# A change to a kernel

A Trainium2 kernel in raw Bass. Each change is traced through the code before it is run; then its result is given, and at the end why.

## The inputs

The reference program's inputs, by name, type and shape:

~~~text
L0_attn_hidden_states: float32 [4, 1024, 256]
L0_attn_Wq: float32 [256, 256]
L0_attn_Wk: float32 [256, 128]
L0_attn_Wv: float32 [256, 128]
L0_attn_Wo: float32 [256, 256]
L0_ffn_w1: float32 [1024, 256]
L0_ffn_b1: float32 [1024]
L0_ffn_w2: float32 [256, 1024]
L0_ffn_b2: float32 [256]
~~~

## The kernel

This version passes the check below. Parts that the changes do not touch are left out, as marked.

~~~python
from contextlib import ExitStack
import concourse.bass as bass
from concourse import mybir
F32 = mybir.dt.float32
F32R = mybir.dt.float32r
BF16 = mybir.dt.bfloat16
I32 = mybir.dt.int32
ALU = mybir.AluOpType
ACT = mybir.ActivationFunctionType
AX_X = mybir.AxisListType.X
RMAX = bass.bass_isa.ReduceOp.max
P = 128
# ... lines 13 to 19 left out
TC = CH // P
def kernel_program(nc, x, Wq, Wk, Wv, Wo, w1, b1, w2, b2, out):
    B, S, D = x.shape
    F = w1.shape[0]
    T = S // P
    NC = S // CH
    KD = D // P
    FT = F // P
    H, HD = 16, D // 16
    KVH = Wk.shape[1] // HD
    REP = H // KVH
    QT = H * HD // P
    HT = P // HD
    NQ = 4
# ... lines 34 to 39 left out
    VW = HD + 1
    assert (KD, QT, NC, T, KVH * HD) == (2, 2, 2, 8, P)
    STEPS = [(c, g, kb) for c in range(NC) for g in range(H // NQ) for kb in range(TC * (c + 1))]
    NSTEP = len(STEPS)
    NG = NC * H // NQ
    GROUP_END = [max(i for i, (c, g, _) in enumerate(STEPS) if c * (H // NQ) + g == n) for n in range(NG)]
    C1 = GROUP_END[H // NQ - 1] + 1
    NHID = 3
# ... lines 48 to 59 left out
    with ExitStack() as ctx:
# ... lines 61 to 68 left out
        before = sb("before", [P, P], BF16)
        after = sb("after", [P, P], BF16)
# ... lines 71 to 83 left out
        xn = sb("xn", [P, T, D])
# ... lines 85 to 97 left out
        def link(eng, chain, counter):
            def f(ins):
                counter[0] += 1
                ins.then_inc(chain, 1)
# ... lines 102 to 123 left out
        def set_up():
            with ExitStack() as own:
                def tile(name, shape, dt=F32):
                    return own.enter_context(nc.sbuf_tensor("s_" + name, shape, dt))
# ... lines 128 to 140 left out
                with nc.Block(no_gpsimd_drain=True) as block:
# ... lines 142 to 150 left out
                    def _(act):
# ... lines 152 to 155 left out
                        act.dma_start(xn[:, :, :], x[0].rearrange("(t p) d -> p t d", p=P)).then_inc(x_in, 16)
                        act.wait_ge(wqkv_in, 48)
                        for src, (hi, _) in w_columns():
                            act.activation(hi, src, ACT.Copy).then_inc(w_first, 1)
# ... lines 160 to 195 left out
                    def _(dve):
                        lk = link(dve, set_dve, [0])
                        for n, (nat, s) in enumerate(((w1_nat, w1_in), (w2_nat, w2_in))):
# ... lines 199 to 201 left out
                            dve.tensor_reduce(wsum[:, n, T:T + 1], wsum[:, n, 0:T], AX_X, ALU.add).then_inc(wabs_done, 1)
# ... lines 203 to 213 left out
                        def ternary(n, nat):
                            flat = nat[:, :, :].rearrange("p a n -> p (a n)")
                            lk(dve.tensor_scalar(w_tmp[:, :], flat, thr[:, n, 1:2], None, ALU.is_le))
                            ins = dve.scalar_tensor_tensor(flat, flat, thr[:, n, 0:1], w_tmp[:, :], ALU.is_ge, ALU.subtract)
                            ins.then_inc(wabs_done, 1)
# ... lines 219 to 225 left out
                        dve.tensor_reduce(bound[:, 6:8], gram[:, :].rearrange("p (m n) -> p m n", n=P), AX_X, ALU.add).then_inc(gram_sum_done, 1)
# ... lines 227 to 269 left out
        def general_path():
# ... lines 271 to 289 left out
            with ExitStack() as own:
                def tile(name, shape, dt=F32):
                    return own.enter_context(nc.sbuf_tensor("g_" + name, shape, dt))
# ... lines 293 to 298 left out
                v_sb = tile("v_sb", [P, T, KVH * VW + 32 - VW])
# ... lines 300 to 308 left out
                mean_row = tile("mean_row", [P, D])
# ... lines 310 to 322 left out
                score_row = rden_bc[:, :, :].rearrange("p a n -> p (a n)")
# ... lines 324 to 350 left out
                def row_maxima():
# ... lines 352 to 357 left out
                    with nc.Block(no_gpsimd_drain=True) as block:
                        @block.sync
                        def _(sp):
                            for i in range(NPART):
                                for g in range(H // NQ):
                                    sp.dma_start(q_stack[i * HD:(i + 1) * HD, g * NQ:(g + 1) * NQ, CH:S],
                                                 q_parts[half_rows(g), g // QT, QPART[i], CH:S]).then_inc(stack_in[1], 16)
# ... lines 365 to 385 left out
                    with nc.Fori(0, T) as t:
                        with nc.Block(no_gpsimd_drain=True) as block:
# ... lines 388 to 399 left out
                            def _(dve):
# ... lines 401 to 405 left out
                                for h in range(H):
                                    dve.wait_ge(sc_done, h + 1)
                                    ps = sc_ps[:, 2 * (h % 2):2 * (h % 2) + 2, :].rearrange("p a n -> p (a n)")
                                    dve.tensor_tensor(masked, ps, mask, ALU.add).then_inc(masked_done, 1)
# ... lines 410 to 418 left out
                            def _(act):
                                act.wait_ge(max_row_done, 1)
                                act.activation(parts[:, 0, :], aux_ps[0:H, 0, 0:P], ACT.Copy).then_inc(aux_first, 1)
# ... lines 422 to 430 left out
                DOTS_AT, RANK_AT = 6, 19
                LN_AT = 5
                def jobs_of(main, prep, prev):
# ... lines 434 to 444 left out
                    if prep:
                        s = C1 if main else 0
                        s1 = C1 if main else -7
                        at = (s, s, s + 1, s + 2) if main else (1, 2, 3, 4)
# ... lines 449 to 462 left out
                def turn(b, main, prep, prev, x_next):
# ... lines 464 to 485 left out
                    with nc.Block(no_gpsimd_drain=True) as block:
                        @block.sync
                        def _(sp):
                            def stack_q(c):
                                cs = slice(c * CH, (c + 1) * CH)
                                for i in range(NPART):
                                    for g in range(H // NQ):
                                        sp.dma_start(q_stack[i * HD:(i + 1) * HD, g * NQ:(g + 1) * NQ, cs],
                                                     q_parts[half_rows(g), g // QT, QPART[i], cs]).then_inc(stack_in[c], 16)
                            def stack_k():
                                for i in range(NPART):
                                    for g in range(H // NQ):
                                        sp.dma_start(k_stack[i * HD:(i + 1) * HD, 2 * g:2 * g + 2, :],
                                                     k_parts[g * 2 * HD:(g + 1) * 2 * HD, KPART[i], :]).then_inc(kstack_in, 16)
                            def att_group(n):
                                c, g = n // (H // NQ), n % (H // NQ)
                                sp.wait_ge(att_out, n + 1)
                                if g == 0 and (c == 1 or prev):
                                    sp.wait_ge(aux_done, 1 + [i for i, j in enumerate(jobs) if j[1] == "out_proj"][n_prev - 1 + c * TC])
                                h = g * NQ
                                for q in range(NQ):
                                    row = (h % HT + q) * HD
                                    sp.dma_start(attT[row:row + HD, h // HT, :], att_raw[32 * q:32 * q + HD, :]).then_inc(att_in, 16)
                                sp.dma_start(den[h * TC:(h + NQ) * TC, :], att_raw[HD:P:32, :]).then_inc(att_in, 16)
                            def spread_rden(n):
                                sp.wait_ge(rden_done, n + 1)
                                for m in norms[n][1]:
                                    for s in range(TC):
                                        src = rden[m * HT * TC + s:(m + 1) * HT * TC:TC, :]
                                        sp.dma_start(rden_bc[:, m, s * P:(s + 1) * P],
                                                     src.unsqueeze(1).to_broadcast([HT, HD, P])).then_inc(rden_in, 16)
                            if main:
# ... lines 518 to 524 left out
                                if prep:
                                    sp.dma_start(xn[:, :, :], x_next.rearrange("(t p) d -> p t d", p=P)).then_inc(x_in, 16)
# ... lines 527 to 537 left out
                                sp.dma_start(xn[:, 0:x_end, :], xb[:, 0:x_end, :]).then_inc(xres_in, 16)
# ... lines 539 to 546 left out
                                sp.dma_start(ob[:, 0:TC, :], xn[:, 0:TC, :]).then_inc(y_out, 16)
# ... lines 548 to 552 left out
                                if prep:
                                    sp.wait_ge(att_in, 16 * (NQ + 1) * NG)
                                else:
                                    spread_rden(own + 2)
                                    for t in range(TC, T, 2):
                                        sp.wait_ge(y_done, n_prev + t + 2)
                                        sp.dma_start(ob[:, t:t + 2, :], xn[:, t:t + 2, :]).then_inc(y_out, 16)
                                sp.wait_ge(y_out, 16 * (prev + 1 + (0 if prep else TC // 2)))
                            else:
                                sp.wait_ge(q_split, QT * NC)
                                stack_k()
                                stack_q(0)
                            if prep:
                                sp.wait_ge(hid_split_pool, (1 + main) * FT // 2)
# ... lines 567 to 569 left out
                        def _(pe):
                            def job(n, kind, *a):
# ... lines 572 to 581 left out
                                elif kind == "ffn_down":
                                    t, half = a
                                    if t >= TC:
                                        pe.wait_ge(hid_split, FT // 2)
                                        pe.wait_ge(hid_split_pool, FT // 2)
# ... lines 587 to 598 left out
                                elif kind == "transpose":
                                    k, c = a
                                    pe.wait_ge(xn_done, TC * (c + 1))
# ... lines 602 to 617 left out
                                elif kind == "mean_row":
                                    pe.wait_ge(xn_done, T)
# ... lines 620 to 679 left out
                        def _(act):
                            def job(n, kind, *a):
# ... lines 682 to 691 left out
                                elif kind == "transpose" and not main:
                                    k, c = a
                                    act.wait_ge(aux_done, n + 1)
                                    act.activation(xT_hi[:, k, c * CH:(c + 1) * CH], ps, ACT.Copy).then_inc(aux_first, 1)
                                elif kind in ("k_proj", "q_proj"):
# ... lines 697 to 701 left out
                                    act.activation(dst, ps, ACT.Copy).then_inc(aux_first, 1)
# ... lines 703 to 709 left out
                                elif kind == "score_row":
                                    act.wait_ge(aux_done, n + 1)
                                    act.activation(score_row[:, a[0] * CH:(a[0] + 1) * CH], ps, ACT.Copy).then_inc(row_done, 1)
# ... lines 713 to 750 left out
                        def _(pool):
                            def residual(t, u):
# ... lines 753 to 758 left out
                                pool.tensor_tensor(x_tile, x_tile, gate[:, t % TC, :], ALU.add).then_inc(y_done, 1)
# ... lines 760 to 769 left out
                        def _(dve):
# ... lines 771 to 779 left out
                            def job(n, kind, *a):
                                bank, before_it = bank_of[n]
                                ps = aux_ps[:, bank, :]
                                if kind == "ffn_up":
# ... lines 784 to 786 left out
                                    ins = dve.tensor_copy(h_hi[:, f, :], whole)
                                    if u % 2:
                                        ins.then_inc(hi_done, 1)
# ... lines 790 to 792 left out
                                elif kind == "ffn_down" and a[1]:
# ... lines 794 to 797 left out
                                    dve.tensor_tensor(gate[:, t % TC, :], ps[:, 0:D], b2_bc[:, :], ALU.add).then_inc(z_done, 1)
# ... lines 799 to 819 left out
                                elif kind in ("k_proj", "q_proj"):
# ... lines 821 to 825 left out
                                    ins = dve.tensor_tensor(resid[:, :], ps, part[0], ALU.subtract)
                                    ins.then_inc(aux_free[bank], 1)
                                    dve.wait_ge(aux_free[bank], before_it + 1)
                                    lk(dve.tensor_copy(part[1], resid[:, :]))
                                    ins = dve.tensor_tensor(part[2], resid[:, :], part[1], ALU.subtract)
                                    if kind == "q_proj":
                                        ins.then_inc(q_split, 1)
                                        dve.wait_ge(q_split, 1 + QT * c + a[0])
                                    else:
                                        lk(ins)
                                elif kind == "mean_row":
                                    dve.wait_ge(aux_done, n + 1)
                                    dve.tensor_scalar(mean_row[:, :], ps[:, 0:D], 1.0 / S, None, ALU.mult).then_inc(aux_free[bank], 1)
# ... lines 839 to 843 left out
                            def normalise_x(t):
                                for k in (t, t + 1):
                                    dve.tensor_scalar(xn[:, k, :], xn[:, k, :], mv[:, k, 0:1], rstd[:, k:k + 1], ALU.subtract, ALU.mult).then_inc(xn_done, 1)
                                dve.wait_ge(xn_done, t + 2)
# ... lines 848 to 856 left out
                            def token_scores():
# ... lines 858 to 867 left out
                                dve.tensor_tensor(score[:, :], score[:, :], score_t[:, :], ALU.add).then_inc(score_done, 1)
                            def rank(t):
# ... lines 870 to 872 left out
                                own, at = score[:, t:t + 1], slice(t * P, (t + 1) * P)
# ... lines 874 to 906 left out
                            for i in range(last_step + 1 if not main else NSTEP + LAG):
# ... lines 908 to 931 left out
                                if prep:
# ... lines 933 to 937 left out
                                    if S1 + RANK_AT <= i < S1 + RANK_AT + T:
                                        rank(i - S1 - RANK_AT)
                            if main:
                                for j in jobs_at(NSTEP + LAG - 0.5, 999):
                                    if j[1] == "out_proj" and j[2] == TC:
# ... lines 943 to 950 left out
                with nc.Fori(1, B - 1) as b:
                    turn(b, True, True, True, x[b + 1])
                turn(B - 1, True, False, True, None)
        (f_dve_chain, f_pool_chain, aux_done, aux_free0, aux_free1, xn_done, xsum_done, xT_first, xT_done, qk_first, q_split, k_split,
         v_init, v_done, far_done, dots_done, score_done, row_done, lm_done, sc_done, exp_done, tri_done, local_done, pv_done,
         att_out, att_in, rden_done, rden_in, attT_done, hi_done, lo_dve, lo_pool, z_done, gate_done, prod_done, y_done, xres_in, y_out,
         x_next_in, q_in0, q_in1, q_in2, k_in0, k_in1, k_in2, k_in3) = named(
            "f_dve_chain f_pool_chain aux_done aux_free0 aux_free1 xn_done xsum_done xT_first xT_done qk_first q_split k_split "
            "v_init v_done far_done dots_done score_done row_done lm_done sc_done exp_done tri_done local_done pv_done "
# ... lines 960 to 962 left out
        def fast_path():
            with ExitStack() as own:
                def tile(name, shape, dt=F32):
                    return own.enter_context(nc.sbuf_tensor("f_" + name, shape, dt))
                VP = KVH * VW + 32 - VW
                xT_hi = tile("xT_hi", [P, KD, S], F32R)
                xT_lo = tile("xT_lo", [P, KD, S], F32R)
                q_parts = tile("q_parts", [P, QT, 3, S], BF16)
                k_parts = tile("k_parts", [P, 3, S], BF16)
                q_stack = tile("q_stack", [P, QSLOTS, NQ, CH], BF16)
                k_stack = tile("k_stack", [P, KVH, S], BF16)
                v_sb = tile("v_sb", [P, 2, T, VP])
# ... lines 975 to 979 left out
                h_hi = tile("h_hi", [P, FT, CH], F32R)
                h_lo = tile("h_lo", [P, FT, CH], F32R)
                gate = tile("gate", [P, TC, D])
                x_res = tile("x_res", [P, TC, D])
                mean_row = tile("mean_row", [P, D])
                xsum = mean_row
                att_raw = tile("att_raw", [P, CH])
                attT = tile("attT", [P, QT, CH])
                den = tile("den", [P, P])
                rden_bc = tile("rden_bc", [P, QT, CH])
# ... lines 990 to 996 left out
                lm_pad = tile("lm_pad", [P, T + 2], BF16)
                score_row = rden_bc[:, :, :].rearrange("p a n -> p (a n)")
                junk = resid[:, :].bitcast(BF16)
                TOTAL = B * NSTEP
                PRE, TAIL = 24, 12
                GROUPS = H // NQ
# ... lines 1003 to 1037 stand in the diff
                    first_job[j[1:]] = n
                def jobs_at(lo, hi):
                    return [(n,) + j[1:] for n, j in enumerate(jobs) if lo <= j[0] < hi]
                bank_of, used = [], [0, 0]
                for j in jobs:
                    if j[1] == "ffn_down" and j[4]:
                        bank_of.append(bank_of[first_job[j[1:4] + (0,)]])
# ... lines 1045 to 1049 left out
                for b in range(B):
                    for c in range(NC):
                        o, chunk = b * NSTEP, b * NC + c
                        if chunk < B * NC - 1:
                            norms.append((chunk, (0, 1), GROUPS * (chunk + 1), o + RECIP_AT[c], o + SPREAD_AT[c], o + HEADS_AT[c]))
                        else:
                            e = GEND[GROUPS * chunk + 1]
                            norms.append((chunk, (0,), GROUPS * chunk + 2, e + 5, e + 6, e + 8))
                            norms.append((chunk, (1,), GROUPS * (chunk + 1), TOTAL + 3, TOTAL + 4, TOTAL + 5))
                spread_by = [16 * TC * sum(len(n[1]) for n in norms[:i + 1]) for i in range(len(norms))]
# ... lines 1060 to 1066 stand in the diff
                with nc.Block(no_gpsimd_drain=True) as block:
                    @block.sync
                    def _(sp):
                        def fill_q(n):
                            b, c, g = n // NG, n % NG // GROUPS, n % GROUPS
                            m = g // QT
                            if n >= QSLOTS:
                                sp.wait_ge(sc_done, 2 * (GEND[n - QSLOTS] + 1))
                            sp.wait_ge(q_split, QT * NC * b + QT * c + m + 1)
                            for i in range(NPART):
                                src = q_parts[half_rows(g), m, QPART[i], c * CH:(c + 1) * CH]
                                sp.dma_start(q_stack[i * HD:(i + 1) * HD, n % QSLOTS, :, :], src).then_inc(q_in[n % QSLOTS], 16)
                        def fill_k(b, g):
                            if b:
                                sp.wait_ge(sc_done, 2 * (GEND[(b - 1) * NG + GROUPS + g] + 1))
                            sp.wait_ge(k_split, NC * (b + 1))
                            for i in range(NPART):
                                src = k_parts[g * 2 * HD:(g + 1) * 2 * HD, KPART[i], :]
                                sp.dma_start(k_stack[i * HD:(i + 1) * HD, 2 * g:2 * g + 2, :], src).then_inc(k_in[g], 16)
                        def att_group(n):
                            chunk, g = n // GROUPS, n % GROUPS
                            sp.wait_ge(att_out, n + 1)
                            if g == 0 and chunk:
                                sp.wait_ge(aux_done, first_job[("out_proj", (chunk - 1) // NC, (chunk - 1) % NC * TC + TC - 1)] + 1)
                            h = g * NQ
                            for q in range(NQ):
                                row = (h % HT + q) * HD
                                sp.dma_start(attT[row:row + HD, h // HT, :], att_raw[32 * q:32 * q + HD, :]).then_inc(att_in, 16)
                            sp.dma_start(den[h * TC:(h + NQ) * TC, :], att_raw[HD:P:32, :]).then_inc(att_in, 16)
                        def spread_rden(i):
                            sp.wait_ge(rden_done, i + 1)
                            for m in norms[i][1]:
                                for q in range(TC):
                                    src = den[m * HT * TC + q:(m + 1) * HT * TC:TC, :]
                                    sp.dma_start(rden_bc[:, m, q * P:(q + 1) * P],
                                                 src.unsqueeze(1).to_broadcast([HT, HD, P])).then_inc(rden_in, 16)
                        stored = 0
                        for s in range(-PRE, TOTAL + TAIL):
                            b, i = s // NSTEP, s % NSTEP
                            if s == -14:
                                for g in range(GROUPS):
                                    fill_k(0, g)
                                    if g < QSLOTS:
                                        fill_q(g)
                            for n in range(B * NG):
# ... lines 1112 to 1119 stand in the diff
                                sp.wait_ge(xsum_done, b + 1)
                                sp.dma_start(xn[:, :, :], x[b + 1].rearrange("(t p) d -> p t d", p=P)).then_inc(x_next_in, 16)
                            for n in range(B * NG):
                                if GEND[n] + 3 == s:
                                    att_group(n)
                            for n, (_, _, _, _, at, _) in enumerate(norms):
                                if at == s:
                                    spread_rden(n)
                            for q in range(B * NC):
                                bq, c = q // NC, q % NC
                                if bq * NSTEP + XRES_AT[c] == s:
                                    sp.wait_ge(y_out, 16 * q)
                                    sp.dma_start(x_res[:, :, :], x[bq].rearrange("(t p) d -> p t d", p=P)[:, c * TC:(c + 1) * TC, :]).then_inc(xres_in, 16)
                                if q < B * NC - 1 and bq * NSTEP + STORE_AT[c] == s:
                                    sp.wait_ge(y_done, TC * (q + 1))
                                    sp.dma_start(out[bq].rearrange("(t p) d -> p t d", p=P)[:, c * TC:(c + 1) * TC, :], x_res[:, :, :]).then_inc(y_out, 16)
                        for t in range(TC):
                            sp.wait_ge(y_done, B * T - TC + t + 1)
                            sp.dma_start(out[B - 1].rearrange("(t p) d -> p t d", p=P)[:, TC + t, :], x_res[:, t, :]).then_inc(y_out, 16)
                        sp.wait_ge(y_out, 16 * (B * NC - 1 + TC))
                    @block.tensor
                    def _(pe):
                        def job(n, kind, b, *a):
                            bank, before_it = bank_of[n]
                            ps = aux_ps[:, bank, :]
                            if before_it and not (kind == "ffn_down" and a[1]):
                                pe.wait_ge(aux_free[bank], before_it)
                            if kind == "ffn_up":
# ... lines 1148 to 1154 left out
                            elif kind == "ffn_down":
                                t, half = a
                                q, chunk = t % TC, b * NC + t // TC
                                for lo in lo_done:
                                    pe.wait_ge(lo, (FT * chunk + (half + 1) * FT // 2) // 2)
                                for f in range(half * FT // 2, (half + 1) * FT // 2):
                                    for part in (h_hi, h_lo):
                                        last = pe.matmul(ps[:, 0:D], part[:, f, q * P:(q + 1) * P], w2T[:, f, :],
                                                         start=(f == 0 and part is h_hi), stop=(f == FT - 1 and part is h_lo))
                            elif kind == "out_proj":
# ... lines 1165 to 1170 left out
                            elif kind == "transpose":
                                k, c = a
                                pe.wait_ge(xn_done, T * b + TC * (c + 1))
                                for q in range(TC):
                                    last = pe.transpose(ps[:, q * P:(q + 1) * P], xn[:, c * TC + q, k * P:(k + 1) * P], ident[:, :])
                            elif kind in ("k_proj", "q_proj"):
                                m, c = a if kind == "q_proj" else (QT, a[0])
                                pe.wait_ge(xT_done, KD * NC * b + KD * (c + 1))
                                ws, xs = slice(m * P, (m + 1) * P), slice(c * CH, (c + 1) * CH)
                                mms = [(w, xp, k) for k in range(KD) for w, xp in ((wqkv_hi, xT_hi), (wqkv_hi, xT_lo), (wqkv_lo, xT_hi))]
                                for i, (w, xp, k) in enumerate(mms):
# ... lines 1182 to 1189 stand in the diff
                                                         start=(i == 0), stop=(i == len(mms) - 1))
                            elif kind == "mean_row":
                                pe.wait_ge(xsum_done, b + 1)
                                last = pe.matmul(ps[:, 0:D], ones[:, :], xsum[:, :], start=True, stop=True)
                            elif kind == "score_row":
                                pe.wait_ge(score_done, b + 1)
# ... lines 1196 to 1198 left out
                            elif kind == "dilate":
# ... lines 1200 to 1216 left out
                        def values(s):
# ... lines 1218 to 1229 left out
                            ends = [(v_sb[:, b % 2], lo, end), (v_far, end, CH)]
                            for w, first, stop in ends:
                                if first == stop:
                                    continue
                                for q in range(NQ):
                                    j = (g * NQ + q) // REP
                                    last = pe.matmul(att_ps[32 * q:32 * q + 32, n % 2, first:stop], w[:, kb, j * VW:j * VW + 32],
# ... lines 1237 to 1239 left out
                        for s in range(-PRE, TOTAL + TAIL):
                            for j in jobs_at(s - 0.5, s):
                                job(*j)
                            if 0 <= s < TOTAL:
# ... lines 1244 to 1248 left out
                            if 0 <= s < TOTAL and s % 2:
                                scores(s, 1)
                            if s % 2 and 3 <= s < TOTAL + 3:
# ... lines 1252 to 1254 left out
                    def _(act):
                        def job(n, kind, b, *a):
                            bank, before_it = bank_of[n]
                            ps = aux_ps[:, bank, :]
                            if kind == "ffn_up":
                                c, f = a
                                u = (b * NC + c) * FT + f
# ... lines 1262 to 1265 left out
                            elif kind == "transpose" and not b:
                                k, c = a
                                act.wait_ge(aux_done, n + 1)
                                act.activation(xT_hi[:, k, c * CH:(c + 1) * CH], ps, ACT.Copy).then_inc(xT_first, 1)
                            elif kind in ("k_proj", "q_proj"):
# ... lines 1271 to 1273 left out
                                if kind == "k_proj":
                                    dst = k_parts[:, 0, cs]
                                    if b and c == 0:
                                        for g in range(GROUPS):
                                            act.wait_ge(k_in[g], 16 * NPART * b)
                                else:
                                    dst = q_parts[:, a[0], 0, cs]
                                    if b:
                                        for r in range(HT // NQ):
                                            last_fill = (b - 1) * NG + c * GROUPS + a[0] * HT // NQ + r
                                            act.wait_ge(q_in[last_fill % QSLOTS], 16 * NPART * (last_fill // QSLOTS + 1))
                                act.activation(dst, ps, ACT.Copy).then_inc(qk_first, 1)
                            elif kind == "v_proj":
# ... lines 1287 to 1298 stand in the diff
                                if a[0] == 0 and b:
                                    act.wait_ge(attT_done, norm_of(NC * (b - 1), 0) + 1)
                                act.activation(score_row[:, a[0] * CH:(a[0] + 1) * CH], ps, ACT.Copy).then_inc(row_done, 1)
                                act.wait_ge(row_done, 2 * b + a[0] + 1)
                                act.sem_inc(aux_free[bank], 1)
                        def gates(chunk):
                            act.wait_ge(z_done, TC * (chunk + 1))
                            act.activation(gate[:, :, :], gate[:, :, :], ACT.Silu).then_inc(gate_done, 1)
                        def exps(s, u):
# ... lines 1308 to 1312 left out
                            act.activation(probs[:, s % NPROB, us, lo:CH], sc_ps[:, us, lo:CH], ACT.Exp,
                                           bias=shift[:, 0:1], scale=HD ** -0.5).then_inc(exp_done, 1)
                        for s in range(-PRE, TOTAL + TAIL):
# ... lines 1316 to 1319 left out
                            if 0 <= s < TOTAL:
# ... lines 1321 to 1323 left out
                            for j in jobs_at(s, s + 0.5):
                                job(*j)
                            if 0 <= s < TOTAL and s % 2:
                                exps(s, 1)
                    @block.gpsimd
                    def _(pool):
                        lk = link(pool, f_pool_chain, [0])
# ... lines 1331 to 1346 stand in the diff
                            pool.tensor_tensor(x_res[:, t % TC, :], x_res[:, t % TC, :], gate[:, t % TC, :], ALU.add).then_inc(y_done, 1)
                        def split_rest(b, c, f):
                            u = (b * NC + c) * FT + f
                            pool.wait_ge(hi_done, u // 2 + 1)
                            pool.tensor_tensor(h_lo[:, f, :], hid[:, u % NHID, :], h_hi[:, f, :].bitcast(F32),
                                               ALU.subtract).then_inc(lo_done[1], 1)
                        def causal(s):
# ... lines 1354 to 1358 left out
                                               pattern=[[0, NQ], [1, P]], channel_multiplier=-1).then_inc(tri_done, 1)
                        for s in range(-PRE, TOTAL + TAIL):
                            for when in (jobs_at(s - 0.5, s), jobs_at(s, s + 0.5)):
                                for _, kind, b, *a in when:
                                    if kind == "out_proj":
                                        residual(b, *a)
# ... lines 1365 to 1381 stand in the diff
                            for t in range(T - 1):
                                dve.tensor_scalar(near[:, t, :], before[:, :], landmark[:, t:t + 1], None, ALU.max)
                            dve.tensor_tensor(v_far[:, :, :], v_sb[:, b % 2], landmark[:, :].unsqueeze(2).to_broadcast([P, T, VP]),
                                              ALU.mult).then_inc(far_done, 1)
                            dve.wait_ge(far_done, b + 1)
                        def local(s):
# ... lines 1388 to 1393 left out
                        def job(n, kind, b, *a):
                            bank, before_it = bank_of[n]
                            ps = aux_ps[:, bank, :]
                            if kind == "ffn_up":
                                c, f = a
                                u = (b * NC + c) * FT + f
                                dve.wait_ge(aux_free[bank], before_it + 1)
                                ins = dve.tensor_copy(h_hi[:, f, :], hid[:, u % NHID, :])
                                if u % 2:
                                    ins.then_inc(hi_done, 1)
                                else:
                                    lk(ins)
                                    dve.tensor_tensor(h_lo[:, f, :], hid[:, u % NHID, :], h_hi[:, f, :].bitcast(F32),
                                                      ALU.subtract).then_inc(lo_done[0], 1)
                            elif kind == "ffn_down" and a[1]:
# ... lines 1409 to 1413 left out
                                dve.tensor_tensor(gate[:, t % TC, :], ps[:, 0:D], b2_bc[:, :], ALU.add).then_inc(z_done, 1)
                                dve.wait_ge(z_done, tile_no + 1)
                                dve.sem_inc(aux_free[bank], 1)
                            elif kind == "out_proj":
# ... lines 1418 to 1436 left out
                            elif kind in ("k_proj", "q_proj"):
                                c = a[-1]
                                order = c if kind == "k_proj" else NC + c * QT + a[0]
                                part = [(k_parts[:, r, c * CH:(c + 1) * CH] if kind == "k_proj" else
                                         q_parts[:, a[0], r, c * CH:(c + 1) * CH]) for r in range(3)]
                                dve.wait_ge(qk_first, (QT + 1) * NC * b + order + 1)
# ... lines 1443 to 1445 left out
                                split, count_to = (k_split, NC * b + c + 1) if kind == "k_proj" else (q_split, QT * NC * b + c * QT + a[0] + 1)
                                dve.tensor_tensor(part[2], resid[:, :], part[1], ALU.subtract).then_inc(split, 1)
                                dve.wait_ge(split, count_to)
                            elif kind == "mean_row":
                                dve.wait_ge(aux_done, n + 1)
                                dve.tensor_scalar(mean_row[:, :], ps[:, 0:D], 1.0 / S, None, ALU.mult).then_inc(aux_free[bank], 1)
# ... lines 1452 to 1456 left out
                        def normalise_x(t):
                            for k in (t, t + 1):
                                dve.tensor_scalar(xn[:, k, :], xn[:, k, :], mv[:, k, 0:1], rstd[:, k:k + 1], ALU.subtract, ALU.mult).then_inc(xn_done, 1)
# ... lines 1460 to 1464 left out
                        def token_scores(b):
# ... lines 1466 to 1477 left out
                            dve.tensor_tensor(score[:, :], score[:, :], score_t[:, :], ALU.add).then_inc(score_done, 1)
                        def rank(b, t):
# ... lines 1480 to 1482 left out
                            mine, at = score[:, t:t + 1], slice(t * P, (t + 1) * P)
# ... lines 1484 to 1575 left out
~~~

## The check

Each version is built for the chip and then run in the instruction-level simulator with its race detector on. The run must end, and the outputs must be finite and agree with the reference within bounds. A version can fail by a data race, a semaphore race, a deadlock, NaN or inf, wrong values, a read of memory that it has not written, or a refusal by the build. The simulator fills memory that was never written with NaN and refuses most reads of bytes that still belong to an earlier tile.

## Change 1, to the kernel above

~~~diff
--- before.py
+++ after.py
@@ -1003,35 +1003,36 @@
                 GEND = [b * NSTEP + e for b in range(B) for e in GROUP_END]
                 TRIS = [sum(has_tri(i % NSTEP) for i in range(s + 1)) for s in range(TOTAL)]
                 LOCALS = [sum(has_local(i % NSTEP) for i in range(s + 1)) for s in range(TOTAL)]
-                LN_AT, NORMAL_AT, DOTS_AT, TOKEN_AT, RANK_AT = 5, 10, 20, 24, 32
-                RECIP_AT, SPREAD_AT, HEADS_AT = (20, 52), (21, 53), (25, 56)
-                XRES_AT, STORE_AT = (14, 46), (32, 60)
+                LN_AT, NORMAL_AT, SUM_AT, DOTS_AT, TOKEN_AT, RANK_AT = 5, 10, 11, 22, 26, 28
+                RECIP_AT, SPREAD_AT, HEADS_AT = (20, 52), (21, 53), (23, 56)
+                XRES_AT, STORE_AT = (16, 32), (29, 62)
+                FILL_K_AT = (40, 41, 42, 48)
+                UP_AT = (5.5, 19.5)
                 jobs = []
                 for b in range(B):
                     o, p = b * NSTEP, (b - 1) * NSTEP
                     if b:
-                        jobs += [(p + 16, "mean_row", b)]
-                        jobs += [(p + at, "transpose", b, n % KD, n // KD) for n, at in enumerate((19, 19, 20, 21))]
-                        jobs += [(p + 22 + c, "k_proj", b, c) for c in range(NC)]
-                        jobs += [(p + at, "q_proj", b, n % QT, n // QT) for n, at in enumerate((24, 26, 29, 31))]
-                        jobs += [(p + 30, "score_row", b, i) for i in range(2)]
-                        jobs += [(p + 41, "dilate", b)]
-                        jobs += [(p + 42, "v_proj", b, i) for i in range(2)]
-                        jobs += [(p + 43.5, "ffn_up", b, 0, f) for f in range(FT)]
+                        jobs += [(p + 19, "mean_row", b)]
+                        jobs += [(p + at, "transpose", b, n % KD, n // KD) for n, at in enumerate((20, 20, 21, 21))]
+                        jobs += [(p + 27, "score_row", b, i) for i in range(2)]
+                        jobs += [(p + 36 + c, "k_proj", b, c) for c in range(NC)]
+                        jobs += [(p + 38 + m, "q_proj", b, m, 0) for m in range(QT)]
+                        jobs += [(p + 39, "dilate", b)]
+                        jobs += [(p + 40 + 2 * i, "v_proj", b, i) for i in range(T // 2)]
                     else:
                         jobs += [(-24, "mean_row", b)]
                         jobs += [(-23 + n, "transpose", b, n % KD, n // KD) for n in range(KD * NC)]
                         jobs += [(-19, "k_proj", b, c) for c in range(NC)]
-                        jobs += [(-18 + n, "q_proj", b, n % QT, n // QT) for n in range(QT * NC)]
+                        jobs += [(-18 + m, "q_proj", b, m, 0) for m in range(QT)]
                         jobs += [(-14, "score_row", b, i) for i in range(2)]
-                        jobs += [(-13, "v_proj", b, i) for i in range(2)]
-                        jobs += [(-8.5, "ffn_up", b, 0, f) for f in range(FT)]
+                        jobs += [(-13, "v_proj", b, i) for i in range(T // 2)]
                         jobs += [(0, "dilate", b)]
-                    jobs += [(o + 10 + i, "ffn_down", b, i // 2, i % 2) for i in range(2 * TC)]
-                    jobs += [(o + 17.5, "ffn_up", b, 1, f) for f in range(FT)]
-                    jobs += [(o + 27 + t, "out_proj", b, t) for t in range(TC)]
-                    jobs += [(o + 34 + i, "ffn_down", b, TC + i // 2, i % 2) for i in range(2 * TC)]
-                    jobs += [(o + (57 + t // 2), "out_proj", b, TC + t) for t in range(TC)]
+                    jobs += [(o + 1 + 2 * m, "q_proj", b, m, 1) for m in range(QT)]
+                    jobs += [(o + at, "ffn_up", b, c, f) for c, at in enumerate(UP_AT) for f in range(FT)]
+                    jobs += [(o + 12 + i, "ffn_down", b, i // 2, i % 2) for i in range(2 * TC)]
+                    jobs += [(o + 24 + t, "out_proj", b, t) for t in range(TC)]
+                    jobs += [(o + 28 + i, "ffn_down", b, TC + i // 2, i % 2) for i in range(2 * TC)]
+                    jobs += [(o + 57 + t if b + 1 < B else TOTAL + 6, "out_proj", b, TC + t) for t in range(TC)]
                 jobs.sort(key=lambda j: j[0])
                 first_job = {}
                 for n, j in enumerate(jobs):
@@ -1060,7 +1061,8 @@
                 def norm_of(chunk, k):
                     return max(i for i, n in enumerate(norms) if n[0] == chunk and k >= n[1][0])
                 def gates_at(s):
-                    return [b * NC + c for b in range(B) for c, at in enumerate((17.5, 43.5)) if b * NSTEP + at == s]
+                    return [b * NC + c for b in range(B) for c, at in enumerate((UP_AT[1], NSTEP + UP_AT[0] if b + 1 < B else 39.5))
+                            if b * NSTEP + at == s]
                 def group_of(s):
                     c, g, _ = STEPS[s % NSTEP]
                     return s // NSTEP * NG + c * GROUPS + g
@@ -1112,8 +1114,9 @@
                                 if GEND[n] + 1 == s:
                                     if n + QSLOTS < B * NG:
                                         fill_q(n + QSLOTS)
-                                    if n % NG >= GROUPS and b < B and n // NG + 1 < B:
-                                        fill_k(n // NG + 1, n % GROUPS)
+                            for g, at in enumerate(FILL_K_AT):
+                                if s >= 0 and i == at % NSTEP and 0 < s // NSTEP + (at < NSTEP) < B:
+                                    fill_k(s // NSTEP + (at < NSTEP), g)
                             if 0 <= s < TOTAL and i == 0 and b + 1 < B:
                                 sp.wait_ge(aux_done, first_job[("transpose", b, KD - 1, NC - 1)] + 1)
                                 sp.wait_ge(dots_done, T * (b + 1))
@@ -1182,8 +1185,8 @@
                                     last = pe.matmul(ps, w[:, k, ws], xp[:, k, xs], start=(i == 0), stop=(i == len(mms) - 1))
                             elif kind == "v_proj":
                                 pe.wait_ge(xT_done, KD * NC * (b + 1))
-                                for q in range(TC):
-                                    t = a[0] * TC + q
+                                for q in range(2):
+                                    t = a[0] * 2 + q
                                     mms = [(xp, w, k) for k in range(KD) for xp, w in ((xT_hi, wqkv_hi), (xT_lo, wqkv_hi), (xT_hi, wqkv_lo))]
                                     for i, (xp, w, k) in enumerate(mms):
                                         last = pe.matmul(ps[:, q * P:(q + 1) * P], xp[:, k, t * P:(t + 1) * P], w[:, k, D + P:NW],
@@ -1287,12 +1290,10 @@
                                 act.wait_ge(aux_done, n + 1)
                                 if not b:
                                     act.wait_ge(v_init, 1)
-                                for q in range(TC):
-                                    t = a[0] * TC + q
-                                    last = act.activation(v_sb[:, b % 2, t, 0:KVH * VW].rearrange("p (j w) -> p j w", w=VW)[:, :, 0:HD],
-                                                          ps[:, q * P:(q + 1) * P].rearrange("p (j d) -> p j d", d=HD), ACT.Copy)
-                                last.then_inc(v_done, 1)
-                                act.wait_ge(v_done, 2 * b + a[0] + 1)
+                                t = a[0] * 2
+                                act.activation(v_sb[:, b % 2, t:t + 2, 0:KVH * VW].rearrange("p t (j w) -> p t j w", w=VW)[:, :, :, 0:HD],
+                                               ps[:, 0:2 * P].rearrange("p (t j d) -> p t j d", t=2, d=HD), ACT.Copy).then_inc(v_done, 1)
+                                act.wait_ge(v_done, T // 2 * b + a[0] + 1)
                                 act.sem_inc(aux_free[bank], 1)
                             elif kind == "score_row":
                                 act.wait_ge(aux_done, n + 1)
@@ -1331,16 +1332,15 @@
                         lk(pool.memset(v_sb[:, :, :, :], 0.0))
                         pool.memset(v_sb[:, :, :, 0:KVH * VW].rearrange("p a t (j w) -> p (a t) j w", w=VW)[:, :, :, HD:VW],
                                     1.0).then_inc(v_init, 1)
-                        def token_sum(b):
-                            if b:
+                        def token_sum(b, t):
+                            if b and t == 1:
                                 pool.wait_ge(aux_done, first_job[("mean_row", b - 1)] + 1)
-                            for t in range(1, T):
-                                pool.wait_ge(xn_done, T * b + t + 1)
-                                ins = pool.tensor_tensor(xsum[:, :], xn[:, 0, :] if t == 1 else xsum[:, :], xn[:, t, :], ALU.add)
-                                if t < T - 1:
-                                    lk(ins)
-                                else:
-                                    ins.then_inc(xsum_done, 1)
+                            pool.wait_ge(xn_done, T * b + t + 1)
+                            ins = pool.tensor_tensor(xsum[:, :], xn[:, 0, :] if t == 1 else xsum[:, :], xn[:, t, :], ALU.add)
+                            if t < T - 1:
+                                lk(ins)
+                            else:
+                                ins.then_inc(xsum_done, 1)
                         def residual(b, t):
                             pool.wait_ge(xres_in, 16 * (b * NC + t // TC + 1))
                             pool.wait_ge(prod_done, b * T + t + 1)
@@ -1365,17 +1365,18 @@
                                     if kind == "ffn_up" and a[1] % 2:
                                         split_rest(b, *a)
                             if s == -PRE:
-                                token_sum(0)
+                                for t in range(1, T):
+                                    token_sum(0, t)
                             if 0 <= s < TOTAL:
-                                if s % NSTEP == NORMAL_AT + 4 and s // NSTEP + 1 < B:
-                                    token_sum(s // NSTEP + 1)
                                 if has_tri(s % NSTEP):
                                     causal(s)
+                                if 1 <= s % NSTEP - SUM_AT + 1 < T and s // NSTEP + 1 < B:
+                                    token_sum(s // NSTEP + 1, s % NSTEP - SUM_AT + 1)
                     @block.vector
                     def _(dve):
                         lk = link(dve, f_dve_chain, [0])
                         def commit(b):
-                            dve.wait_ge(v_done, 2 * (b + 1))
+                            dve.wait_ge(v_done, T // 2 * (b + 1))
                             if b:
                                 dve.wait_ge(pv_done, b * NSTEP - 2)
                                 dve.wait_ge(local_done, LOCALS[b * NSTEP - 1])
~~~

### Trace

1. Hunks in order. (a) Schedule constants: LN_AT and NORMAL_AT stay, SUM_AT=11 is new, and DOTS, TOKEN, RANK, HEADS, XRES, STORE and most job times move. k_proj and q_proj go late in the previous batch, q_proj chunk 1 goes into its own batch, v_proj becomes T//2 jobs, and out_proj chunk 1 goes one per step. (b) `gates_at`: semaphores `z_done`, `gate_done`, buffer `gate`. (c) `fill_k` times: `k_in`, `k_stack`. (d) PE v_proj: two tiles per aux bank. (e) ACT v_proj: one 4-D copy, `v_done` once per job. (f) `token_sum` takes t: `xsum`, `xsum_done`. (g) Pool calls of it. (h) `commit` waits `T // 2 * (b + 1)`.

2. Sizes. T=8, NC=2, TC=4, KD=QT=2, H=16 and GROUPS=4. KVH*HD=128 and D=256, so HD=16, KVH=8, VW=17. NSTEP=4*4+4*8=48, and GROUP_END is 3, 7, 11, 15, 23, 31, 39, 47. The q_in names give QSLOTS=3.

3. v_proj. Jobs a=0..3 give t=0,2,4,6, and PE fills columns 0:256 of the bank. The start of q=1 clears bits, but the q=0 sum is complete, so its data stays. The output view is [P,2,8,16] with partition plus three free dims, and the PSUM input is split as t=2, j=8, d=16. Shapes agree, and the fp32 read is aligned. `v_done` reaches 4(b+1); ACT waits 4b+a+1, and commit waits 4(b+1). Printed users agree. Unprinted users of `v_done` cannot be read.

4. Is v_sb[b%2] still read? v_proj(2) is at step 88. Batch 0's last values are issued near step 50 on PE, before that v_proj, and ACT waits `aux_done, n + 1`. PE matmuls complete in program order, so those reads have ended.

5. q/k counts. Order per batch is k0, k1, q(0,0), q(1,0), then q(0,1) at o+1 and q(1,1) at o+3. `order = NC + c*QT + a[0]` gives 0..5 in the same sequence, and q_split rises in it. fill_q(4) at s=8 needs q_split 3, made at step 1; fill_q(6) at 16 needs 4, made at step 3. Batch 1's group 8 is filled at GEND[5]+1=32 and needs q_split 5, made only at step 38. SP therefore stands at 32 until step 38. Behind it are x_res at 32 (used at 57) and att_group(5) at 34. Group 6 values end near 41, so DVE needs group 5's copies only then. Groups 6 and 7 have q from fills at 16 and 24. No cycle there.

6. fill_k. At 40, 41, 42 for g=0..2, and at i=0 of the next batch for g=3 (48%48=0, guard s//48>0). k_proj ends at 37. Reads of old k_stack by group 3 of chunk 1 end at 47, and the function waits `sc_done`. The first use of the g=3 heads in the new batch is step 60. `k_in` for b=2 is waited by ACT at step 84. Every g is filled once per batch.

7. xT. ffn_up(b,1) at o+19.5 reads batch b; transposes for b+1 follow at 20, 20, 21, 21 on PE, and xT is written after their aux_done. q_proj chunk 1 at o+1 and o+3 and v_proj to p+46 read the right batch.

8. Open accumulation in aux banks. ffn_down halves are at 12/13 to 18/19 and 28/29 to 34/35. mean_row at 19 and out_proj at 60 sit on equal times; the sort is stable, so mean_row(b+1) follows ffn_down of b, and out_proj(b,7) precedes ffn_down(b+1). No job falls between two halves.

9. token_sum. s%48=11..17 gives t=1..7; t=1 waits for the previous mean_row, t=7 raises xsum_done, and mean_row is at 19. Each t waits xn_done T*b+t+1. The middle sums keep `lk`. The aliased mean_row was last read by token_scores of the prior batch, earlier on DVE than these normalisations.

10. score_row aliases rden_bc. Spread is at 21, heads at 23, ACT writes at 27 after waiting `attT_done`, and ranks run from 28, presumably to 35. The next spread at 53 follows a reciprocal at 52 on DVE. Closed by `act.wait_ge(attT_done, ...)`.

11. x_res and gate. Load 16, residual 24..27, store 29, load 32 (waits y_out), residual 57..60, store 62, load 64. Gates: chunk 0 is complete at 19 and activated at 19.5; chunk 1 is complete at 35 and activated at 53.5, or 39.5 in the last batch. The last batch's heads are at TOTAL+5 and its out_proj at TOTAL+6, inside TAIL=12.

12. att_group on SP. Group 8 (end 51) is at s=54 and waits aux_done of out_proj(0,7), now at step 60; it was 58. Until then group 8's copies out of att_raw do not start, and evacuation of group 9, whose values are issued about PE step 57, must wait for them. Does out_proj t=7 need DVE work behind that evacuation? With banks alternating, t=7 at 60 needs the bank of t=5, whose DVE job is at 58. PE must also pass values(56) and values(57) at 59, which may need local work of those steps. Before the change t=7 needed only a step-57 job. If evacuation stands after the jobs of step 58, PE reaches t=7 and the chain opens. If it stands before them, there is a cycle. Its place is in left-out lines.

13. Other SP items held behind step 54: fill_q(12) at 56 serves step 64. q for groups 10 and 11 is filled at 48 and 52, and k for the step-60 heads at 48. The spread at 53 is ahead of the block, so heads at 56 and out_proj at 57 can run.

14. Weighing. Counts, shapes, aliases and banks agree on every printed line. The riskiest place is the SP wait of step 12; only a hidden placement could turn it into a deadlock, and no printed line shows one. The riskiest new access is the two-tile copy into v_sb, closed by `act.wait_ge(aux_done, n + 1)` and the commit count of 4(b+1). The forecast is that the version should pass, with deadlock the main alternative.

Verdict before the run: it passes the check (chance of passing: 62 in 100).

### Result

The version passed the check.

## Why change 1 passed

A near version deadlocked:

~~~text
DeadlockException: Deadlock detected!
simulate(): machine quiescent with 5 timeline(s) still parked — deadlock:
  The program has branches, so an instruction said to be still to come may never run.
  Core 0: SP is stuck at I-8746 (DMACopy, kernel.py:1141): y_done (Sem155) is 31 and must be >= 32. Everything found on this core that adds to it has run; PL I-15121 (TensorTensor, kernel.py:1347) is the last in program order.
[cut]
~~~

From that version to this one:

~~~diff
--- before.py
+++ after.py
@@ -1033,5 +1033,5 @@
                     jobs += [(o + 24 + t, "out_proj", b, t) for t in range(TC)]
                     jobs += [(o + 28 + i, "ffn_down", b, TC + i // 2, i % 2) for i in range(2 * TC)]
-                    jobs += [(o + 57 + t, "out_proj", b, TC + t) for t in range(TC)]
+                    jobs += [(o + 57 + t if b + 1 < B else TOTAL + 6, "out_proj", b, TC + t) for t in range(TC)]
                 jobs.sort(key=lambda j: j[0])
                 first_job = {}
~~~

The tightest place is the end of the schedule. The printed loops of SP, PE, ACT and Pool walk `for s in range(-PRE, TOTAL + TAIL)` with `TAIL` 12, so the last step is TOTAL+11, and a job with a later time is simply never emitted. The printed message puts the final `y_done` wait at 32 = B*T with T=8, so B=4.

In the near version the last batch has o = TOTAL-48, so `o + 57 + t` gives TOTAL+9, +10, +11 and +12. The fourth `out_proj` lies outside both `jobs_at(s - 0.5, s)` and `jobs_at(s, s + 0.5)`. Its residual never raises `y_done`. SP's last store waits for `B * T - TC + t + 1` = 32 at t=3 and sees 31, exactly as reported, with every printed contributor already run.

This version writes `else TOTAL + 6`. That is inside the loop, and after the last chunk's second head half, whose `norms` entry ends `TOTAL + 3, TOTAL + 4, TOTAL + 5`. All 32 residuals exist, so the four final stores and the `y_out` wait can finish. For the earlier batches `o + 57 + t` falls at steps 9 to 12 of the next batch, well inside the range. The deciding rule comes from the code: no wait may ask for more than the increments actually emitted by a bounded loop. The message confirms it for the near version.

On a chip. No chip run of this version is shown, and a pass in the simulator leaves that open.

The trace in hindsight. The forecast was right. Step 11 decided it: heads at TOTAL+5, out_proj at TOTAL+6, "inside TAIL=12". It did not count the emitted `y_done` increments or mark this as the tightest place. Step 1 says "out_proj chunk 1 goes one per step"; in the last batch all four jobs share TOTAL+6, as step 11 has it. Step 12 left a possible cycle resting on the hidden place of the group evacuation; the pass settles that for the simulator. Step 2 inferred three q slots from names, and steps 9 and 10 leaned on left-out DVE lines. The final step named the SP wait of step 12 as the riskiest place and the v_sb copy as the riskiest new access, while the near run broke at the tail.

To carry over. When job times in a software-pipelined schedule move, compute the last batch's latest time against the bounds of the emitting loop, and count the resulting increments against the final wait.
